# Rescheduling of the four engine programs: quantisation start-up, retention state and value matmuls, and the hand-over to the second FFN

A Trainium2 kernel in raw Bass, reviewed for correctness before it was run.

## The reference

~~~python
import numpy as np
import jax
import jax.numpy as jnp
def _softmax(x, axis=-1):
    return jax.nn.softmax(x, axis=axis)
def _gelu(x):
    return jax.nn.gelu(x, approximate=True)
def _silu(x):
    return jax.nn.silu(x)
def _sigmoid(x):
    return jax.nn.sigmoid(x)
def _layernorm(x, axis=-1, eps=1e-05):
    m = jnp.mean(x, axis=axis, keepdims=True)
    v = jnp.var(x, axis=axis, keepdims=True)
    return (x - m) / jnp.sqrt(v + eps)
def _scatter_add(tgt, idx, src, axis=0):
    return tgt.at[idx].add(src)
def _segment_sum(src, seg, n):
    return jax.ops.segment_sum(src, seg, n)
kernel_name = 'mk_macaron_d1_jaxref_r8_2306fb'
def setup_inputs(seed: int=0):
    np.random.seed(seed)
    _w = jnp.asarray
    def _L0_attn_setup():
        import jax, jax.numpy as jnp
        import numpy as np
        NHEADS = 16
        SCALE_BASE = 512.0
        EPS = 1e-05
        def _rotate_every_two(x):
            x1 = x[..., ::2]
            x2 = x[..., 1::2]
            return jnp.stack([-x2, x1], axis=-1).reshape(x.shape)
        def _xpos(x, offset=0):
            B, T, C = x.shape
            dim_scale = (jnp.arange(0, C, 2, dtype=jnp.float32) + 0.4 * C) / (1.4 * C)
            pos = jnp.arange(offset, offset + T, dtype=jnp.float32)
            scale = dim_scale[None, :] ** (pos[:, None] / SCALE_BASE)
            inv_freq = 1.0 / 10000.0 ** (jnp.arange(0, C, 2, dtype=jnp.float32) / C)
            sinusoid = pos[:, None] * inv_freq[None, :]
            sin = jnp.repeat(jnp.sin(sinusoid) * scale, 2, axis=-1)
            cos = jnp.repeat(jnp.cos(sinusoid) * scale, 2, axis=-1)
            return x * cos[None] + _rotate_every_two(x) * sin[None]
        def _decay_mask(H, T, dtype):
            gamma = 1.0 - 2.0 ** (-5.0 - jnp.arange(H, dtype=jnp.float32))
            idx = jnp.arange(T)
            diff = idx[:, None] - idx[None, :]
            exp = jnp.where(diff >= 0, diff, 0).astype(jnp.float32)
            mask = jnp.where(diff[None] >= 0, gamma[:, None, None] ** exp[None], 0.0)
            return (mask.astype(dtype), gamma)
        key = jax.random.key(seed)
        ks = jax.random.split(key, 4)
        B, T, C = (4, 128, 256)
        s = 0.02
        return {'x': jax.random.normal(ks[0], (B, T, C), dtype=jnp.float32), 'w_qkv': jax.random.normal(ks[1], (C, 3 * C), dtype=jnp.float32) * s, 'w_g': jax.random.normal(ks[2], (C, C), dtype=jnp.float32) * s, 'w_proj': jax.random.normal(ks[3], (C, C), dtype=jnp.float32) * s, 'gn_weight': jnp.ones((C,), dtype=jnp.float32), 'gn_bias': jnp.zeros((C,), dtype=jnp.float32)}
    _L0_attn_in = _L0_attn_setup()
    def _L0_ffn_setup():
        import jax, jax.numpy as jnp
        import numpy as np
        B, S, H, I = (1, 64, 256, 768)
        def _quantized_matmul(x, w, scale):
            wq = w.astype(jnp.float8_e4m3fn).astype(x.dtype)
            y = jnp.einsum('bsi,io->bso', x, wq)
            return y * scale
        key = jax.random.key(seed)
        ks = jax.random.split(key, 7)
        return {'x': jax.random.normal(ks[0], (B, S, H), dtype=jnp.float32), 'gate_w': jax.random.normal(ks[1], (H, I), dtype=jnp.float32) * 0.02, 'up_w': jax.random.normal(ks[2], (H, I), dtype=jnp.float32) * 0.02, 'down_w': jax.random.normal(ks[3], (I, H), dtype=jnp.float32) * 0.02, 'gate_scale': jax.random.uniform(ks[4], (I,), dtype=jnp.float32, minval=0.5, maxval=1.5), 'up_scale': jax.random.uniform(ks[5], (I,), dtype=jnp.float32, minval=0.5, maxval=1.5), 'down_scale': jax.random.uniform(ks[6], (H,), dtype=jnp.float32, minval=0.5, maxval=1.5)}
    _L0_ffn_in = _L0_ffn_setup()
    _d = {'L0_attn_x': _L0_attn_in['x'], 'L0_attn_w_qkv': _L0_attn_in['w_qkv'], 'L0_attn_w_g': _L0_attn_in['w_g'], 'L0_attn_w_proj': _L0_attn_in['w_proj'], 'L0_attn_gn_weight': _L0_attn_in['gn_weight'], 'L0_attn_gn_bias': _L0_attn_in['gn_bias'], 'L0_ffn_gate_w': _L0_ffn_in['gate_w'], 'L0_ffn_up_w': _L0_ffn_in['up_w'], 'L0_ffn_down_w': _L0_ffn_in['down_w'], 'L0_ffn_gate_scale': _L0_ffn_in['gate_scale'], 'L0_ffn_up_scale': _L0_ffn_in['up_scale'], 'L0_ffn_down_scale': _L0_ffn_in['down_scale']}
    _x0 = _d['L0_attn_x']
    _d['L0_attn_x'] = jax.random.normal(jax.random.fold_in(jax.random.key(seed), 1), (1, 1024, 256), dtype=_x0.dtype)
    del _x0
    return _d
def reference(L0_attn_x, L0_attn_w_qkv, L0_attn_w_g, L0_attn_w_proj, L0_attn_gn_weight, L0_attn_gn_bias, L0_ffn_gate_w, L0_ffn_up_w, L0_ffn_down_w, L0_ffn_gate_scale, L0_ffn_up_scale, L0_ffn_down_scale):
    def _L0_attn_ref(x, w_qkv, w_g, w_proj, gn_weight, gn_bias):
        import jax, jax.numpy as jnp
        import numpy as np
        NHEADS = 16
        SCALE_BASE = 512.0
        EPS = 1e-05
        def _rotate_every_two(x):
            x1 = x[..., ::2]
            x2 = x[..., 1::2]
            return jnp.stack([-x2, x1], axis=-1).reshape(x.shape)
        def _xpos(x, offset=0):
            B, T, C = x.shape
            dim_scale = (jnp.arange(0, C, 2, dtype=jnp.float32) + 0.4 * C) / (1.4 * C)
            pos = jnp.arange(offset, offset + T, dtype=jnp.float32)
            scale = dim_scale[None, :] ** (pos[:, None] / SCALE_BASE)
            inv_freq = 1.0 / 10000.0 ** (jnp.arange(0, C, 2, dtype=jnp.float32) / C)
            sinusoid = pos[:, None] * inv_freq[None, :]
            sin = jnp.repeat(jnp.sin(sinusoid) * scale, 2, axis=-1)
            cos = jnp.repeat(jnp.cos(sinusoid) * scale, 2, axis=-1)
            return x * cos[None] + _rotate_every_two(x) * sin[None]
        def _decay_mask(H, T, dtype):
            gamma = 1.0 - 2.0 ** (-5.0 - jnp.arange(H, dtype=jnp.float32))
            idx = jnp.arange(T)
            diff = idx[:, None] - idx[None, :]
            exp = jnp.where(diff >= 0, diff, 0).astype(jnp.float32)
            mask = jnp.where(diff[None] >= 0, gamma[:, None, None] ** exp[None], 0.0)
            return (mask.astype(dtype), gamma)
        B, T, C = x.shape
        H = NHEADS
        D = C // H
        qkv = x @ w_qkv
        q, k, v = jnp.split(qkv, 3, axis=-1)
        q = _xpos(q, offset=0)
        k = _xpos(k, offset=0)
        q = q.reshape(B, T, H, D).transpose(0, 2, 1, 3)
        k = k.reshape(B, T, H, D).transpose(0, 2, 1, 3)
        v = v.reshape(B, T, H, D).transpose(0, 2, 1, 3)
        mask, _ = _decay_mask(H, T, x.dtype)
        scores = jnp.einsum('bhtd,bhsd->bhts', q, k) * D ** (-0.5)
        scores = scores * mask[None]
        y = jnp.einsum('bhts,bhsd->bhtd', scores, v)
        yg = y.transpose(0, 2, 1, 3).reshape(B * T, H, D)
        mu = jnp.mean(yg, axis=-1, keepdims=True)
        var = jnp.var(yg, axis=-1, keepdims=True)
        yn = (yg - mu) / jnp.sqrt(var + EPS)
        yn = yn.reshape(B * T, C) * gn_weight[None] + gn_bias[None]
        yn = yn.reshape(B, T, C)
        out = jax.nn.silu(x @ w_g) * yn
        return out @ w_proj
    def _L0_ffn_ref(x, gate_w, up_w, down_w, gate_scale, up_scale, down_scale):
        import jax, jax.numpy as jnp
        import numpy as np
        B, S, H, I = (1, 64, 256, 768)
        def _quantized_matmul(x, w, scale):
            wq = w.astype(jnp.float8_e4m3fn).astype(x.dtype)
            y = jnp.einsum('bsi,io->bso', x, wq)
            return y * scale
        gate = jax.nn.silu(_quantized_matmul(x, gate_w, gate_scale))
        up = _quantized_matmul(x, up_w, up_scale)
        fuse = gate * up
        return _quantized_matmul(fuse, down_w, down_scale)
    x = L0_attn_x
    x = x + 0.5 * _L0_ffn_ref(_layernorm(x, axis=-1), L0_ffn_gate_w, L0_ffn_up_w, L0_ffn_down_w, L0_ffn_gate_scale, L0_ffn_up_scale, L0_ffn_down_scale)
    x = x + _L0_attn_ref(_layernorm(x, axis=-1), L0_attn_w_qkv, L0_attn_w_g, L0_attn_w_proj, L0_attn_gn_weight, L0_attn_gn_bias)
    x = x + 0.5 * _L0_ffn_ref(_layernorm(x, axis=-1), L0_ffn_gate_w, L0_ffn_up_w, L0_ffn_down_w, L0_ffn_gate_scale, L0_ffn_up_scale, L0_ffn_down_scale)
    return x
_drawn_inputs = setup_inputs
def setup_inputs(seed=0):
    import zlib
    import numpy as np
    out = dict(_drawn_inputs(seed))
    spreads = {'L0_attn_gn_weight': (1.0, 0.6), 'L0_attn_gn_bias': (0.0, 0.8)}
    factors = {'L0_ffn_gate_scale': 5.296, 'L0_ffn_up_scale': 6.146, 'L0_ffn_down_scale': 5.964}
    for name, (base, spread) in spreads.items():
        noise = np.random.default_rng([zlib.crc32(name.encode()), seed]).standard_normal(out[name].shape)
        drawn = base * np.exp(spread * noise) if base else spread * noise
        out[name] = jnp.asarray(drawn.astype(out[name].dtype))
    for name, factor in factors.items():
        out[name] = (out[name] * factor).astype(out[name].dtype)
    return out
~~~

## The kernel before

This version passed the check below.

Parts that the change does not touch are left out, as marked.

~~~python
from contextlib import ExitStack
import numpy as np
import concourse.bass as bass
from concourse import mybir
F32, F32R, F16, U32 = mybir.dt.float32, mybir.dt.float32r, mybir.dt.float16, mybir.dt.uint32
ALU = mybir.AluOpType
ACT = mybir.ActivationFunctionType
AX = mybir.AxisListType
P = 128
T, C, I = 1024, 256, 768
H, D = 16, 16
NT = T // P
KC = C // P
NI = I // P
TH = 4
GT = TH * P
NG = NT // TH
HG = 4
EPS = 1e-5
EXP_BITS, HALF_BIT = 0x7F800000, 0x00400000
LIFT = 2.0 ** 20
GRID_MIN = 1.5 * 2.0 ** -6
W_SCALE = 1.125 * 2.0 ** 119
H_SCALE = 2.0 ** -90
F_SCALE = 2.0 ** -60
GRID_SLOTS = 3
X_ROOTS = 3
NORM_ON_ACT = [0, 1, 2, 3, 4, 5, 6, 7]
CUTS = [0, 128, 384, 768]
PIECES = [(m, a, b) for a, b in zip(CUTS, CUTS[1:]) for m in ("gate", "up")] + [("down", 0, 3), ("down", 3, 6)]
SUB_ON_POOL = [0, 1, 2, 4, 5, 6, 7]
def subs(n):
    on_pool = sum(q < n for q in SUB_ON_POOL)
    return n - on_pool, on_pool
PRODUCTS = ([(g, i) for g in range(NG) for i in range(3)] + [(g, i) for g in range(NG) for i in range(3, NI)]
            + [(g, i) for g in range(NG, 2 * NG) for i in range(NI)])
PIECES_NEEDED = [2, 4, 4, 6, 6, 6]
REST_ON_POOL = [3, 4, 9, 10]
FUSE_SLOTS = 4
SG_SLOTS = 4
WARM_UP = 3
def rests(n):
    on_pool = sum(j < n for j in REST_ON_POOL)
    return n - on_pool, on_pool
def norms(n):
    on_act = sum(t < n for t in NORM_ON_ACT)
    return n - on_act, on_act
def products_until(g, i):
    return PRODUCTS.index((g, i)) + 1
def rotation_table():
    f = np.float32
    dim_scale = (np.arange(0, C, 2, dtype=f) + f(0.4 * C)) / f(1.4 * C)
    pos = np.arange(T, dtype=f)
    scale = dim_scale[None, :] ** (pos[:, None] / f(512.0))
    inv_freq = f(1.0) / f(10000.0) ** (np.arange(0, C, 2, dtype=f) / f(C))
    angle = pos[:, None] * inv_freq[None, :]
    cos = (np.cos(angle) * scale).astype(np.float64)
    sin = (np.sin(angle) * scale).astype(np.float64)
    head = np.arange(C // 2) * 2 // D
    log_gamma = np.log1p(-(2.0 ** (-5.0 - head)))
# ... lines 61 to 69 left out
def macaron(nc, x, w_qkv, w_g, w_proj, gn_w, gn_b, gate_w, up_w, down_w, gate_s, up_s, down_s,
            rotation_t, mask_t, out):
    with ExitStack() as ctx:
        def sb(name, shape, dt=F32):
            return ctx.enter_context(nc.sbuf_tensor(name, shape, dt))
        def sem(name):
            return ctx.enter_context(nc.semaphore(name))
# ... lines 77 to 106 left out
        rot = sb("rot", [P, 2, 2 * C])
        qT = sb("qT", [P, 2, KC, P])
        qM = sb("qM", [P, KC, 2, P])
        kT = sb("kT", [P, KC, P])
        v2 = sb("v2", [P, 2, H, 2 * D])
        sc = sb("sc", [P, HG, KC, 2, P])
        kvm = sb("kvm", [P, KC, P])
        state = sb("state", [P, 2, KC, P])
        yT = sb("yT", [P, 2, KC, P])
        wsum = sb("wsum", [P, KC, H])
# ... lines 117 to 143 left out
        bank = [ctx.enter_context(nc.psum_tensor(f"bank{i}", [P, 512], F32)) for i in range(8)]
        turn = [(bank[0], bank[1])] * 2 + [(bank[1], bank[2]), (bank[5], bank[6])]
        pairs = [[(bank[2], bank[3]), (bank[4], bank[5])], [(bank[1], bank[2]), (bank[3], bank[4])]]
        downs = [bank[6], bank[7]] * TH + [bank[i] for i in (7, 0, 7, 0, 7, 0, 5, 6)]
        b_y, b_qk, b_vg = bank[0][:, 0:C], bank[1], bank[2]
        b_kv = bank[2][:, 0:KC * 2 * D]
        b_sc = bank[3:7]
# ... lines 151 to 169 left out
        down_done, yd_done, x1_done, out_done = (sem(n) for n in ("down_done", "yd_done", "x1_done", "out_done"))
        h2_done, qk_done, rc_done, rs_done, rot_done, vg_done, v_done, sg_done = (
            sem(n) for n in ("h2_done", "qk_done", "rc_done", "rs_done", "rot_done", "vg_done", "v_done", "sg_done"))
        qk_turned, qk_copied, qT_copied = (sem(n) for n in ("qk_turned", "qk_copied", "qT_copied"))
        sc_done, sc_masked, y_done, kv_done, kvm_done, state_done = (
            sem(n) for n in ("sc_done", "sc_masked", "y_done", "kv_done", "kvm_done", "state_done"))
        yT_done, y_turned, wsum_done, wv_done, gd_done, gsq_done, gvar_done, gve_done, grstd_done, gn_done = (
            sem(n) for n in ("yT_done", "y_turned", "wsum_done", "wv_done", "gd_done", "gsq_done", "gvar_done", "gve_done",
                             "grstd_done", "gn_done"))
        gn_turned, ga_done, go_done, proj_done, x2_done = (
# ... lines 180 to 222 left out
        def _(pool):
            def subtract(q):
                pool.wait_ge(added, q + 1)
                pool.tensor_tensor(packed(grid, q), piece(raws[PIECES[q][0]], q), packed(grid, q),
                                   ALU.subtract).then_inc(sub_pool, 1)
            def roots(i):
                a, b = root_groups[i]
# ... lines 230 to 233 left out
            def rest_f(j):
                pool.wait_ge(fhi_done, j + 1)
                g, i = PRODUCTS[j]
                pool.tensor_tensor(flo[:, g % NG, i, :], fuse[:, j % FUSE_SLOTS, :], fhi[:, g % NG, i, :].bitcast(F32),
                                   ALU.subtract).then_inc(flo_pool, 1)
            def add_down(t):
                pool.wait_ge(yd_done, t + 1)
                pool.tensor_tensor(x1[:, t, :], yd[:, t % 2, :], xt[:, t, :], ALU.add).then_inc(x1_done, 1)
            def group_roots(c):
                pool.wait_ge(gvar_done, c + 1)
                if c >= 1:
                    pool.wait_ge(grstd_done, c)
                pool.tensor_scalar(gve[:, :], gvar[:, :], 1.0 / D, EPS, ALU.mult, ALU.add).then_inc(gve_done, 1)
                pool.wait_ge(gve_done, c + 1)
                if c >= 2:
                    pool.wait_ge(gn_done, c - 1)
                pool.tensor_tensor(grstd[:, c % 2], gve[:, :], neg_half[:, :], ALU.pow).then_inc(grstd_done, 1)
            def add_state(c):
                pool.wait_ge(kvm_done, c + 1)
                if c >= 2:
                    pool.wait_ge(state_done, c - 1)
                    pool.wait_ge(gn_done, c - 1)
                pool.wait_ge(y_done, c)
                pool.tensor_tensor(state[:, (c + 1) % 2], state[:, c % 2], kvm[:, :, :], ALU.add).then_inc(state_done, 1)
            pool.memset(neg_half[:, :], -0.5).then_inc(const_done, 1)
            pool.memset(v2[:, :, :, :], 0.0).then_inc(v_zero, 1)
            pool.wait_ge(const_done, 1)
            roots(0)
            roots(1)
            subtract(0)
            subtract(1)
            subtract(2)
            roots(2)
            subtract(4)
            subtract(5)
            rest_f(3)
            subtract(6)
            rest_f(4)
            subtract(7)
            rest_f(9)
            add_down(0)
            add_down(1)
            roots(X_ROOTS)
            roots(X_ROOTS + 1)
            rest_f(10)
            add_down(2)
            add_down(3)
            roots(X_ROOTS + 2)
            roots(X_ROOTS + 3)
            add_down(4)
            add_down(5)
            add_down(6)
            add_down(7)
            roots(X_ROOTS + 4)
            add_state(1)
            for c in range(2, 5):
                group_roots(c - 2)
                roots(X_ROOTS + c + 3)
                add_state(c)
# ... lines 293 to 304 left out
        def _(act):
            def to_weights(q):
                if q in SUB_ON_POOL:
                    act.wait_ge(sub_pool, subs(q + 1)[1])
                else:
# ... lines 310 to 312 left out
            def norm_act(n):
# ... lines 314 to 316 left out
                nc.scalar.activation(h[:, n % TH, :], xt[:, n, :], ACT.Identity, scale=rstd[:, n:n + 1],
                                     bias=shift[:, n:n + 1]).then_inc(h_act, 1)
            def negative_ident():
                act.wait_ge(ident_in, 16)
                nc.scalar.activation(minus[:, :], ident, ACT.Copy, scale=-1.0 / H_SCALE).then_inc(minus_done, 1)
            def low_h(g, k):
# ... lines 323 to 325 left out
                nc.scalar.activation(hlo[:, k, g % NG, :], turn[g][k][:, :], ACT.Copy, scale=H_SCALE).then_inc(hlo_done, 1)
            def turned_vectors():
                act.wait_ge(vec_turned, 1)
                nc.scalar.activation(vec[:, 0:NI], bank[7][:, 0:NI], ACT.Copy, scale=1.0 / (W_SCALE * H_SCALE))
# ... lines 330 to 332 left out
            def half_scale():
                act.wait_ge(ds_in, 16)
                nc.scalar.activation(ds[:, :], ds[:, :], ACT.Copy, scale=0.5 / (W_SCALE * F_SCALE)).then_inc(ds_done, 1)
            def split_h(g, k):
                act.wait_ge(turned, (g if g < NG else g + NG) * TH + TH)
                if g >= NG:
# ... lines 339 to 349 left out
            def split_f(j):
# ... lines 351 to 354 left out
                nc.scalar.activation(fhi[:, g % NG, i, :], fuse[:, j % FUSE_SLOTS, :], ACT.Copy).then_inc(fhi_done, 1)
            def copy_h2(c):
                act.wait_ge(turned, NT + c + 1)
                if c >= 2:
# ... lines 359 to 362 left out
            def copy_v(c):
# ... lines 364 to 369 left out
                nc.scalar.activation(v_own[c % 2], b_vg[:, 0:C].rearrange("p (a e w) -> p a e w", e=2, w=D),
                                     ACT.Copy).then_inc(v_done, 1)
                if c >= SG_SLOTS:
                    act.wait_ge(go_done, c - SG_SLOTS + 1)
                nc.scalar.activation(sg[:, c % SG_SLOTS, :, :], b_vg[:, C:2 * C].rearrange("p (k t) -> p k t", k=KC),
                                     ACT.Silu).then_inc(sg_done, 1)
            def copy_qk(c):
                act.wait_ge(qk_turned, c + 1)
                if c == 0:
# ... lines 379 to 386 left out
                if c >= 2:
                    act.wait_ge(y_done, c - 1)
                nc.scalar.activation(qT[:, c % 2], q_src, ACT.Copy).then_inc(qT_copied, 1)
            def copy_y(c):
                act.wait_ge(y_done, c + 1)
                if c >= 2:
                    act.wait_ge(y_turned, c - 1)
                nc.scalar.activation(yT[:, c % 2, :, :], b_y.rearrange("p (k t) -> p k t", k=KC),
                                     ACT.Copy).then_inc(yT_done, 1)
            def take_y(c):
                act.wait_ge(y_turned, c + 1)
                if c >= 1:
                    act.wait_ge(gvar_done, c)
                nc.scalar.activation(gsq[:, :], b_turned_y[c][:, 0:C], ACT.Square).then_inc(gsq_done, 1)
                if c >= 2:
                    act.wait_ge(gn_done, c - 1)
                nc.scalar.activation(gd[:, c % 2], b_turned_y[c][:, 0:C], ACT.Copy).then_inc(gd_done, 1)
            def affine(c):
                act.wait_ge(gn_turned, c + 1)
                if c >= 1:
                    act.wait_ge(go_done, c)
                for k in range(KC):
                    last = nc.scalar.activation(ga[:, k, :], b_gn[c][:, C + k * P:C + (k + 1) * P], ACT.Identity,
                                                scale=gnw_col[:, k:k + 1], bias=gnb_col[:, k:k + 1])
                last.then_inc(ga_done, 1)
            act.dma_start(ident, mask_t[:, 0:P]).then_inc(ident_in, 16)
            for src, at, n in ((gate_s, 0, NI), (up_s, NI, NI), (gn_w, 2 * NI, KC), (gn_b, 2 * NI + KC, KC)):
                act.dma_start(rows[at:at + n, :], src.rearrange("(i p) -> i p", p=P)).then_inc(rows_in, 16)
            act.wait_ge(const_done, 1)
            nc.scalar.activation(warm[:, :], neg_half[:, 0:1], ACT.Silu)
            norm_act(0)
            norm_act(1)
            turned_vectors()
            negative_ident()
            norm_act(2)
            norm_act(3)
            to_weights(0)
            split_h(0, 0)
            to_weights(1)
            split_h(0, 1)
            low_h(0, 0)
            low_h(0, 1)
            to_weights(2)
            silu(0)
            norm_act(4)
            norm_act(5)
            norm_act(6)
            norm_act(7)
            to_weights(3)
            split_h(1, 0)
            split_h(1, 1)
            silu(1)
            silu(2)
            to_weights(4)
            split_f(0)
            split_f(1)
            silu(3)
            silu(4)
            split_f(2)
            to_weights(5)
            silu(5)
            split_f(3)
            silu(6)
            silu(7)
            split_f(4)
            half_scale()
            split_f(5)
            to_weights(6)
            silu(8)
            split_f(6)
            silu(9)
            split_f(7)
            silu(10)
            split_f(8)
            to_weights(7)
            split_f(9)
            split_f(10)
            silu(11)
            split_f(11)
            copy_h2(0)
            copy_v(0)
            copy_h2(1)
            copy_qk(0)
            copy_v(1)
            copy_h2(2)
            copy_qk(1)
            copy_y(0)
            copy_v(2)
            copy_qk(2)
            copy_h2(3)
            take_y(0)
            copy_y(1)
            for c in range(2, 5):
                copy_h2(c + 2)
                copy_v(c + 1)
                affine(c - 2)
                copy_qk(c + 1)
                take_y(c - 1)
                copy_y(c)
            copy_h2(7)
            copy_v(6)
            affine(3)
            copy_qk(6)
            take_y(4)
            copy_y(5)
            copy_v(7)
            copy_qk(7)
            affine(4)
            copy_y(6)
            c, j0 = NT - 1, NG * NI
            take_y(c - 2)
            split_h(2, 0)
            split_h(2, 1)
            low_h(2, 0)
            low_h(2, 1)
            take_y(c - 1)
            copy_y(c)
            take_y(c)
            silu(j0)
            affine(c - 2)
            silu(j0 + 1)
            affine(c - 1)
            silu(j0 + 2)
            split_f(j0)
            affine(c)
            silu(j0 + 3)
            split_f(j0 + 1)
            split_f(j0 + 2)
            silu(j0 + 4)
            split_h(3, 0)
            split_h(3, 1)
            silu(j0 + 5)
            split_f(j0 + 3)
            silu(j0 + 6)
            split_f(j0 + 4)
            split_f(j0 + 5)
# ... lines 523 to 534 left out
        def _(dve):
            def grid_step(q):
# ... lines 537 to 539 left out
                dve.tensor_scalar(packed(grid, q).bitcast(U32), piece(raws[PIECES[q][0]], q).bitcast(U32),
                                  EXP_BITS, HALF_BIT, ALU.bitwise_and, ALU.bitwise_or).then_inc(exp_done, 1)
            def grid_clip(q):
                dve.wait_ge(exp_done, q + 1)
                dve.tensor_scalar(packed(grid, q), packed(grid, q), GRID_MIN, LIFT, ALU.max, ALU.mult).then_inc(clip_done, 1)
            def grid_add(q):
                dve.wait_ge(clip_done, q + 1)
                w = piece(raws[PIECES[q][0]], q)
                dve.tensor_tensor(w, w, packed(grid, q), ALU.add).then_inc(added, 1)
            def subtract(q):
                dve.wait_ge(added, q + 1)
                dve.tensor_tensor(packed(grid, q), piece(raws[PIECES[q][0]], q), packed(grid, q),
                                  ALU.subtract).then_inc(sub_dve, 1)
            def shift_rows(g):
                a, b = root_groups[g]
                dve.wait_ge(rstd_done, g + 1)
                dve.scalar_tensor_tensor(out=shift[:, a:b], in0=mv[:, a:b, 0], scalar=-1.0, in1=rstd[:, a:b],
                                         op0=ALU.mult, op1=ALU.mult).then_inc(shift_done, 1)
            def tile_stats(n):
# ... lines 559 to 565 left out
                dve.bn_stats(stats[:, n, :], src[:, n % NT, :]).then_inc(stats_done, 1)
            def mean_var(n):
                dve.wait_ge(stats_done, n + 1)
                dve.bn_aggr(mv[:, n, :], stats[:, n, :]).then_inc(aggr_done, 1)
            def norm_stats(a, b):
                for n in range(a, b):
                    tile_stats(n)
                for n in range(a, b):
                    mean_var(n)
            def norm_tile(n):
                dve.wait_ge(rstd_done, roots_until(n))
# ... lines 577 to 579 left out
                dve.tensor_scalar(h[:, n % TH, :], src[:, n % NT, :], mv[:, n, 0:1], rstd[:, n:n + 1],
                                  ALU.subtract, ALU.mult).then_inc(h_done, 1)
            def norm(a, b):
                for n in range(a, b):
                    norm_tile(n)
            def rest_h(g, k):
# ... lines 586 to 588 left out
                dve.scalar_tensor_tensor(out=hlo[:, k, g % NG, :], in0=turn[g][k][:, :], scalar=H_SCALE,
                                         in1=hhi[:, k, g % NG, :].bitcast(F32), op0=ALU.mult,
                                         op1=ALU.subtract).then_inc(hlo_done, 1)
            def fuse_up(j):
                dve.wait_ge(up_done, j + 1)
# ... lines 594 to 605 left out
            def rest_f(j):
# ... lines 607 to 610 left out
                dve.tensor_tensor(flo[:, g % NG, i, :], fuse[:, j % FUSE_SLOTS, :], fhi[:, g % NG, i, :].bitcast(F32),
                                  ALU.subtract).then_inc(flo_dve, 1)
            def scale_down(d):
                dve.wait_ge(down_done, d + 1)
# ... lines 615 to 636 left out
            def rotate(c):
# ... lines 638 to 643 left out
                ro = rot[:, c % 2, :].rearrange("p (i e) -> p i e", e=2)
                dve.tensor_tensor(ro[:, :, 0], rc2[:, :, 0], rs2[:, :, 1], ALU.subtract).then_inc(rot_done, 1)
                dve.tensor_tensor(ro[:, :, 1], rc2[:, :, 1], rs2[:, :, 0], ALU.add).then_inc(rot_done, 1)
            def mask_scores(c, r):
# ... lines 648 to 653 left out
            def mask_kv(c):
# ... lines 655 to 657 left out
                if c >= 2:
                    dve.wait_ge(state_done, c - 1)
                dst = kvm[:, :, :] if c else state[:, 1]
                dve.tensor_tensor(dst.rearrange("p k (r w) -> p k r w", r=HG),
                                  b_kv.rearrange("p (k w) -> p k w", k=KC).unsqueeze(2).to_broadcast([P, KC, HG, 2 * D]),
                                  own.rearrange("p (r w) -> p r w", r=HG).unsqueeze(1).to_broadcast([P, KC, HG, 2 * D]),
                                  ALU.mult).then_inc(kvm_done, 1)
            def per_head(t):
                return t.rearrange("p (h d) -> p h d", h=H)
# ... lines 667 to 674 left out
                last.then_inc(wv_done, 1)
            def group_var(c):
                dve.wait_ge(gsq_done, c + 1)
                if c >= 1:
                    dve.wait_ge(gve_done, c)
                dve.tensor_reduce(gvar[:, :], per_head(gsq[:, :]), AX.X, ALU.add).then_inc(gvar_done, 1)
            def group_norm(c):
                dve.wait_ge(grstd_done, c + 1)
                dve.wait_ge(gd_done, c + 1)
                if c >= 1:
                    dve.wait_ge(gn_turned, c)
                dve.tensor_tensor(per_head(gn[:, :]), per_head(gd[:, c % 2]),
                                  grstd[:, c % 2].unsqueeze(2).to_broadcast([P, H, D]), ALU.mult).then_inc(gn_done, 1)
            def gated(c):
                dve.wait_ge(ga_done, c + 1)
                dve.wait_ge(sg_done, c + 1)
                if c >= 1:
                    dve.wait_ge(proj_done, c)
                dve.tensor_tensor(go[:, :, :], ga[:, :, :], sg[:, c % SG_SLOTS, :, :], ALU.mult).then_inc(go_done, 1)
            def add_proj(c):
                dve.wait_ge(proj_done, c + 1)
                dve.tensor_tensor(x1[:, c, :], b_gn[c][:, C:2 * C], x1[:, c, :], ALU.add).then_inc(x2_done, 1)
            tile_stats(0)
            tile_stats(1)
            mean_var(0)
            mean_var(1)
            tile_stats(2)
            tile_stats(3)
            mean_var(2)
            grid_step(0)
            shift_rows(0)
            mean_var(3)
            grid_step(1)
            grid_clip(0)
            grid_clip(1)
            grid_step(2)
            grid_add(0)
            shift_rows(1)
            grid_clip(2)
            grid_add(1)
            grid_add(2)
            grid_step(3)
            tile_stats(4)
            tile_stats(5)
            mean_var(4)
            tile_stats(6)
            tile_stats(7)
            mean_var(5)
            mean_var(6)
            mean_var(7)
            grid_clip(3)
            grid_step(4)
            grid_add(3)
            shift_rows(2)
            subtract(3)
            fuse_up(0)
            grid_clip(4)
            grid_step(5)
            grid_add(4)
            rest_h(1, 0)
            rest_h(1, 1)
            fuse_up(1)
            grid_clip(5)
            fuse_up(2)
            grid_add(5)
            rest_f(0)
            fuse_up(3)
            fuse_up(4)
            grid_step(6)
            rest_f(1)
            grid_clip(6)
            rest_f(2)
            fuse_up(5)
            grid_add(6)
            grid_step(7)
            fuse_up(6)
            fuse_up(7)
            grid_clip(7)
            grid_add(7)
            rest_f(5)
            fuse_up(8)
# ... lines 756 to 762 left out
            tile_stats(NT)
            mean_var(NT)
            tile_stats(NT + 1)
            mean_var(NT + 1)
            norm_tile(NT)
            scale_down(2)
# ... lines 769 to 772 left out
            tile_stats(NT + 2)
            mean_var(NT + 2)
            center_values()
            rotate_parts(0)
# ... lines 777 to 779 left out
            norm_tile(NT + 2)
            mean_var(11)
            norm_tile(11)
            scale_down(5)
# ... lines 784 to 798 left out
            tile_stats(12)
            mean_var(12)
            mask_kv(1)
            norm_tile(12)
# ... lines 803 to 828 left out
            rotate_parts(7)
            mean_var(16)
            mask_kv(5)
            mean_var(17)
            tile_stats(18)
            gated(3)
            group_var(4)
            rotate(7)
            mask_scores(6, 0)
            mean_var(18)
            mask_scores(6, 1)
            mask_scores(6, 2)
# ... lines 841 to 844 left out
            norm_tile(16)
            mean_var(19)
            norm_tile(17)
            mask_kv(6)
# ... lines 849 to 862 left out
            group_norm(c - 1)
            mean_var(2 * NT + 4)
            gated(c - 2)
            fuse_up(j0)
# ... lines 867 to 871 left out
            rest_f(j0)
            mean_var(2 * NT + 5)
            gated(c)
            add_proj(c - 1)
# ... lines 876 to 878 left out
            tile_stats(2 * NT + 7)
            mean_var(2 * NT + 6)
            mean_var(2 * NT + 7)
            norm_tile(2 * NT + 4)
            norm_tile(2 * NT + 5)
# ... lines 884 to 924 left out
        def _(pe):
            def keep_busy(n):
                for _ in range(n):
                    pe.matmul(bank[6][:, 0:C], zeros[:, 0:P], zeros[:, 0:C], start=True, stop=True)
            def turn_h(g):
                n0 = (g if g < NG else g + NG) * TH
                if g == 1:
                    pe.wait_ge(hlo_done, KC)
                if g == 2:
                    pe.wait_ge(rs_done, NT)
                    pe.wait_ge(sg_done, NT)
                    pe.wait_ge(kvm_done, NT - 1)
                if g == 3:
                    pe.wait_ge(gd_done, NT)
                    pe.wait_ge(x2_done, NT - 1)
                for t in range(TH):
# ... lines 941 to 946 left out
                    for k in range(KC):
                        mm = pe.matmul(turn[g][k][:, t * P:(t + 1) * P], h[:, (n0 + t) % TH, k * P:(k + 1) * P], ident,
                                       is_transpose=True, start=(t == 0), stop=True, skip_group_check=True)
                    mm.then_inc(turned, 1)
            def take_high(g, k):
                pe.wait_ge(minus_done, 1)
                pe.wait_ge(hhi_done, KC * g + k + 1)
                pe.matmul(turn[g][k][:, :], minus[:, :], hhi[:, k, g % NG, :], start=False, stop=True,
                          skip_group_check=True).then_inc(high_taken, 1)
            def first_gate_up():
                for half in (hhi, hlo):
# ... lines 958 to 1027 left out
            def project_qk(c):
# ... lines 1029 to 1037 left out
                mm.then_inc(qk_done, 1)
            def project_vg(c):
                pe.wait_ge(h2_done, c + 1)
                if c == 0:
# ... lines 1042 to 1046 left out
                if c >= 2:
                    pe.wait_ge(kvm_done, c - 1)
                for k in range(KC):
                    pe.matmul(b_vg[:, 0:C], h2[:, c % 2, k, :], wqkv[:, k, 2 * C:3 * C], start=(k == 0), stop=(k == KC - 1))
                for m in range(KC):
                    for k in range(KC):
                        mm = pe.matmul(b_vg[:, C + m * P:C + (m + 1) * P], wg[:, k, m * P:(m + 1) * P],
                                       h2[:, c % 2, k, :], start=(k == 0), stop=(k == KC - 1))
                mm.then_inc(vg_done, 1)
            def turn_qk(c):
                pe.wait_ge(rot_done, 2 * (c + 1))
                if c == 0:
                    pe.wait_ge(fuse_done, NG * NI)
                else:
                    pe.wait_ge(sc_masked, HG * (c - 1) + 1)
                for a in range(2 * KC):
                    mm = pe.transpose(b_qkT[:, a * P:(a + 1) * P], rot[:, c % 2, a * P:(a + 1) * P], ident)
                mm.then_inc(qk_turned, 1)
            def scores(c):
                pe.wait_ge(qk_copied, c + 1)
                pe.wait_ge(qT_copied, c + 1)
                pe.wait_ge(h2_done, min(c + 2, NT))
                if c == 0:
                    pe.wait_ge(fuse_done, NG * NI)
                    pe.wait_ge(yd_done, NT - 1)
                else:
                    pe.wait_ge(sc_masked, HG * c)
                for k in range(KC):
                    for r in range(HG):
                        at = slice(r * 2 * D, (r + 1) * 2 * D)
                        mm = pe.matmul(b_sc[r][:, k * C:(k + 1) * C], kT[at, k, :],
                                       qM[at, k].rearrange("p m t -> p (m t)"), start=True, stop=True)
                mm.then_inc(sc_done, 1)
            def values(c):
                pe.wait_ge(v_done, c + 1)
                if c >= 1:
                    pe.wait_ge(yT_done, c)
                    pe.wait_ge(qT_copied, c + 1)
                    pe.wait_ge(kvm_done, 1)
                if c >= 2:
                    pe.wait_ge(state_done, c - 1)
                if c >= 1:
                    for k in range(KC):
                        pe.matmul(b_y[:, k * P:(k + 1) * P], state[:, c % 2, k, :], qT[:, c % 2, k, :], start=(k == 0), stop=False,
                                  skip_group_check=True)
                if c < NT - 1:
                    update_state(c)
                for k in range(KC):
                    for r in range(HG):
                        if k == 0:
                            pe.wait_ge(sc_masked, c * HG + r + 1)
                        for m in range(2):
                            hd = (k * HG + r) * 2 + m
                            mm = pe.matmul(b_y[r * 2 * D:(r + 1) * 2 * D, k * P:(k + 1) * P], v2[:, c % 2, hd, :],
                                           sc[:, r, k, m, :], start=(c == 0 and m == 0), stop=(m == 1), skip_group_check=True)
                mm.then_inc(y_done, 1)
            def update_state(c):
                pe.wait_ge(rot_done, 2 * (c + 1))
                pe.wait_ge(sg_done, c + 2)
                for k in range(KC):
                    for r in range(HG):
                        a = k * HG + r
                        mm = pe.matmul(b_kv[r * 2 * D:(r + 1) * 2 * D, k * 2 * D:(k + 1) * 2 * D],
                                       rot[:, c % 2, C + a * 2 * D:C + (a + 1) * 2 * D], v_own[c % 2][:, a],
                                       start=True, stop=True)
                mm.then_inc(kv_done, 1)
            def turn_y(c):
                pe.wait_ge(yT_done, c + 1)
                if c == 0:
                    pe.wait_ge(yd_done, NT)
                elif c == NT - 1:
                    pe.wait_ge(sc_masked, HG * NT)
                elif c == NT - 2:
                    pe.wait_ge(gd_done, c)
                    pe.wait_ge(ga_done, c - 1)
                    pe.wait_ge(x2_done, c - 2)
                else:
                    pe.wait_ge(ga_done, c)
                    if c >= 2:
                        pe.wait_ge(x2_done, c - 1)
                for k in range(KC):
                    mm = pe.transpose(b_turned_y[c][:, k * P:(k + 1) * P], yT[:, c % 2, k, :], ident)
                mm.then_inc(y_turned, 1)
            def turn_gn(c):
                pe.wait_ge(gn_done, c + 1)
                if c == NT - 1:
                    pe.wait_ge(yT_done, NT)
                elif c == NT - 2:
                    pe.wait_ge(sc_masked, HG * NT)
# ... lines 1136 to 1140 left out
                mm.then_inc(gn_turned, 1)
            def project_out(c):
                pe.wait_ge(go_done, c + 1)
                if c == 0:
# ... lines 1145 to 1152 left out
            for _ in range(WARM_UP):
                pe.matmul(bank[6][:, :], zeros[:, 0:P], zeros, start=True, stop=True)
            pe.wait_ge(ident_in, 16)
            pe.wait_ge(rows_in, 16 * 4)
# ... lines 1157 to 1177 left out
            gate_up(9, ("gate",))
            gate_up(9, ("up",))
            gate_up(10, ("gate",))
            down(0, 0, NI // 2)
            gate_up(10, ("up",))
            gate_up(11, ("gate",))
            down(1, 0, NI // 2)
            down(0, NI // 2)
            down(1, NI // 2)
            gate_up(11, ("up",))
            down(2)
            down(3)
            turn_h2(0)
            down(4, 0, NI // 2)
            down(5, 0, NI // 2)
            turn_h2(1)
            project_qk(0)
            down(4, NI // 2)
            down(5, NI // 2)
            project_vg(0)
            turn_qk(0)
            down(6)
            project_qk(1)
            scores(0)
            project_vg(1)
            turn_h2(2)
            turn_qk(1)
            project_qk(2)
            values(0)
            scores(1)
            project_vg(2)
            down(7)
            turn_qk(2)
            turn_h2(3)
            turn_y(0)
            values(1)
            project_qk(3)
            scores(2)
            for c in range(2, 5):
                if c >= 3:
                    project_out(c - 3)
                project_vg(c + 1)
                turn_h2(c + 2)
                turn_qk(c + 1)
                turn_gn(c - 2)
                project_qk(c + 2)
                turn_y(c - 1)
                values(c)
                scores(c + 1)
            project_vg(6)
            turn_h2(7)
            project_out(2)
            project_qk(7)
            turn_gn(3)
            turn_qk(6)
            turn_y(4)
            values(5)
            scores(6)
            project_vg(7)
            project_out(3)
            turn_qk(7)
            turn_gn(4)
            values(6)
            turn_y(5)
            scores(7)
            c, j0 = NT - 1, NG * NI
            turn_h(2)
            turn_y(c - 1)
            take_high(2, 0)
            take_high(2, 1)
            values(c)
            project_out(c - 3)
            turn_y(c)
            gate_up(j0, ("gate",))
            turn_gn(c - 2)
            gate_up(j0, ("up",))
            gate_up(j0 + 1, ("gate",))
            gate_up(j0 + 1, ("up",))
            turn_gn(c - 1)
            project_out(c - 2)
            gate_up(j0 + 2, ("gate",))
            gate_up(j0 + 2, ("up",))
            turn_gn(c)
            project_out(c - 1)
            gate_up(j0 + 3, ("gate",))
            project_out(c)
            gate_up(j0 + 3, ("up",))
            gate_up(j0 + 4, ("gate",))
            gate_up(j0 + 4, ("up",))
            turn_h(3)
            gate_up(j0 + 5, ("gate",))
            gate_up(j0 + 5, ("up",))
            gate_up(j0 + 6, ("gate",))
            gate_up(j0 + 6, ("up",))
            gate_up(j0 + 7, ("gate",))
            gate_up(j0 + 7, ("up",))
            down(NT, 0, NI - 2)
            gate_up(j0 + 8, ("gate",))
            down(NT, NI - 2)
            gate_up(j0 + 8, ("up",))
            gate_up(j0 + 9, ("gate",))
# ... lines 1279 to 1293 left out
_INS = ["L0_attn_x", "L0_attn_w_qkv", "L0_attn_w_g", "L0_attn_w_proj", "L0_attn_gn_weight", "L0_attn_gn_bias",
        "L0_ffn_gate_w", "L0_ffn_up_w", "L0_ffn_down_w", "L0_ffn_gate_scale", "L0_ffn_up_scale", "L0_ffn_down_scale"]
def kernel(**inputs):
    import concourse.bacc as bacc
    from concourse.bass_utils import run_bass_kernel_spmd
    nc = bacc.Bacc("TRN2", target_bir_lowering=False, num_devices=1)
    given = {name: np.ascontiguousarray(inputs[name]) for name in _INS}
    given |= {"rotation": rotation_table(), "masks": masks()}
    arrays, args = {}, []
    for name, a in given.items():
        arrays[f"in_{name}"] = a
        args.append(nc.dram_tensor(f"in_{name}", a.shape, mybir.dt.from_np(a.dtype), kind="ExternalInput").ap())
    out = nc.dram_tensor("out", (1, T, C), F32, kind="ExternalOutput").ap()
# ... lines 1307 to 1310 left out
~~~

## The change

The change shortens idle stretches by reordering work that is already synchronised with semaphores. The first weight piece is subtracted on the Vector engine instead of Pool, and the early Scalar work is reordered so that the first products can start sooner. `values` is split into `apply_state`, `update_state` and the score-times-value matmuls, so that each part can be issued where its inputs are ready. Around the last chunks, `project_out`, `turn_qk` and `project_vg` are moved to fill gaps on the tensor engine.

~~~diff
--- before.py
+++ after.py
@@ -27,9 +27,9 @@
 X_ROOTS = 3
 NORM_ON_ACT = [0, 1, 2, 3, 4, 5, 6, 7]
 CUTS = [0, 128, 384, 768]
 PIECES = [(m, a, b) for a, b in zip(CUTS, CUTS[1:]) for m in ("gate", "up")] + [("down", 0, 3), ("down", 3, 6)]
-SUB_ON_POOL = [0, 1, 2, 4, 5, 6, 7]
+SUB_ON_POOL = [1, 2, 4, 5, 6, 7]
 def subs(n):
     on_pool = sum(q < n for q in SUB_ON_POOL)
     return n - on_pool, on_pool
 PRODUCTS = ([(g, i) for g in range(NG) for i in range(3)] + [(g, i) for g in range(NG) for i in range(3, NI)]
@@ -259,9 +259,8 @@
             pool.memset(v2[:, :, :, :], 0.0).then_inc(v_zero, 1)
             pool.wait_ge(const_done, 1)
             roots(0)
             roots(1)
-            subtract(0)
             subtract(1)
             subtract(2)
             roots(2)
             subtract(4)
@@ -413,20 +412,20 @@
             for src, at, n in ((gate_s, 0, NI), (up_s, NI, NI), (gn_w, 2 * NI, KC), (gn_b, 2 * NI + KC, KC)):
                 act.dma_start(rows[at:at + n, :], src.rearrange("(i p) -> i p", p=P)).then_inc(rows_in, 16)
             act.wait_ge(const_done, 1)
             nc.scalar.activation(warm[:, :], neg_half[:, 0:1], ACT.Silu)
+            negative_ident()
             norm_act(0)
             norm_act(1)
-            turned_vectors()
-            negative_ident()
             norm_act(2)
             norm_act(3)
             to_weights(0)
             split_h(0, 0)
+            split_h(0, 1)
             to_weights(1)
-            split_h(0, 1)
             low_h(0, 0)
             low_h(0, 1)
+            turned_vectors()
             to_weights(2)
             silu(0)
             norm_act(4)
             norm_act(5)
@@ -466,10 +465,10 @@
             copy_h2(0)
             copy_v(0)
             copy_h2(1)
             copy_qk(0)
+            copy_h2(2)
             copy_v(1)
-            copy_h2(2)
             copy_qk(1)
             copy_y(0)
             copy_v(2)
             copy_qk(2)
@@ -488,10 +487,10 @@
             affine(3)
             copy_qk(6)
             take_y(4)
             copy_y(5)
+            copy_qk(7)
             copy_v(7)
-            copy_qk(7)
             affine(4)
             copy_y(6)
             c, j0 = NT - 1, NG * NI
             take_y(c - 2)
@@ -700,19 +699,20 @@
             mean_var(1)
             tile_stats(2)
             tile_stats(3)
             mean_var(2)
+            mean_var(3)
             grid_step(0)
             shift_rows(0)
-            mean_var(3)
+            grid_clip(0)
+            grid_add(0)
+            shift_rows(1)
+            subtract(0)
             grid_step(1)
-            grid_clip(0)
             grid_clip(1)
             grid_step(2)
-            grid_add(0)
-            shift_rows(1)
+            grid_add(1)
             grid_clip(2)
-            grid_add(1)
             grid_add(2)
             grid_step(3)
             tile_stats(4)
             tile_stats(5)
@@ -1076,22 +1076,19 @@
                         at = slice(r * 2 * D, (r + 1) * 2 * D)
                         mm = pe.matmul(b_sc[r][:, k * C:(k + 1) * C], kT[at, k, :],
                                        qM[at, k].rearrange("p m t -> p (m t)"), start=True, stop=True)
                 mm.then_inc(sc_done, 1)
+            def apply_state(c):
+                pe.wait_ge(yT_done, c)
+                pe.wait_ge(qT_copied, c + 1)
+                pe.wait_ge(kvm_done, 1)
+                if c >= 2:
+                    pe.wait_ge(state_done, c - 1)
+                for k in range(KC):
+                    pe.matmul(b_y[:, k * P:(k + 1) * P], state[:, c % 2, k, :], qT[:, c % 2, k, :], start=(k == 0), stop=False,
+                              skip_group_check=True)
             def values(c):
                 pe.wait_ge(v_done, c + 1)
-                if c >= 1:
-                    pe.wait_ge(yT_done, c)
-                    pe.wait_ge(qT_copied, c + 1)
-                    pe.wait_ge(kvm_done, 1)
-                if c >= 2:
-                    pe.wait_ge(state_done, c - 1)
-                if c >= 1:
-                    for k in range(KC):
-                        pe.matmul(b_y[:, k * P:(k + 1) * P], state[:, c % 2, k, :], qT[:, c % 2, k, :], start=(k == 0), stop=False,
-                                  skip_group_check=True)
-                if c < NT - 1:
-                    update_state(c)
                 for k in range(KC):
                     for r in range(HG):
                         if k == 0:
                             pe.wait_ge(sc_masked, c * HG + r + 1)
@@ -1101,8 +1098,9 @@
                                            sc[:, r, k, m, :], start=(c == 0 and m == 0), stop=(m == 1), skip_group_check=True)
                 mm.then_inc(y_done, 1)
             def update_state(c):
                 pe.wait_ge(rot_done, 2 * (c + 1))
+                pe.wait_ge(v_done, c + 1)
                 pe.wait_ge(sg_done, c + 2)
                 for k in range(KC):
                     for r in range(HG):
                         a = k * HG + r
@@ -1203,14 +1201,17 @@
             turn_h2(2)
             turn_qk(1)
             project_qk(2)
             values(0)
+            update_state(0)
             scores(1)
             project_vg(2)
             down(7)
             turn_qk(2)
             turn_h2(3)
             turn_y(0)
+            apply_state(1)
+            update_state(1)
             values(1)
             project_qk(3)
             scores(2)
             for c in range(2, 5):
@@ -1221,33 +1222,40 @@
                 turn_qk(c + 1)
                 turn_gn(c - 2)
                 project_qk(c + 2)
                 turn_y(c - 1)
+                apply_state(c)
+                update_state(c)
                 values(c)
                 scores(c + 1)
             project_vg(6)
             turn_h2(7)
             project_out(2)
             project_qk(7)
             turn_gn(3)
             turn_qk(6)
+            apply_state(5)
             turn_y(4)
+            update_state(5)
             values(5)
             scores(6)
-            project_vg(7)
             project_out(3)
             turn_qk(7)
+            project_vg(7)
             turn_gn(4)
+            apply_state(6)
             values(6)
+            update_state(6)
             turn_y(5)
             scores(7)
             c, j0 = NT - 1, NG * NI
             turn_h(2)
             turn_y(c - 1)
+            apply_state(c)
+            project_out(c - 3)
             take_high(2, 0)
             take_high(2, 1)
             values(c)
-            project_out(c - 3)
             turn_y(c)
             gate_up(j0, ("gate",))
             turn_gn(c - 2)
             gate_up(j0, ("up",))
~~~

## The check

The check is the build for the chip, then a run in the instruction-level simulator with its race detector on. The run must end, and the outputs must be finite and agree with the reference within bounds. The ways it can end:

A. it passes
B. a data race: two accesses to the same memory (SBUF, PSUM or DRAM) that nothing orders, a PSUM bank conflict among them
C. a semaphore race: a wait that different increments can meet, or an increment or clear that is not ordered with a wait and can change what the wait sees
D. deadlock or hang: instructions wait on each other for ever, whether the build finds the cycle, the simulator stops, or the run times out
E. NaN or inf turns up in an output or on the way
F. wrong values: finite, but they differ from the reference by more than the check allows
G. a read of memory that was never written or still holds another tile's data, or an access out of bounds
H. the build refuses the kernel: no space, an operand or instruction that the hardware rules do not allow, or a check of the builder such as low-precision accumulation
I. the chip stops the program with an error

## The review, before the run

**Start-up, safe.** With `SUB_ON_POOL = [1, 2, 4, 5, 6, 7]`, `subs` gives `sub_dve` 1 for piece 0 and 2 for piece 3. Pool's counts run 1 to 6 in issue order. DVE issues `subtract(0)` after `grid_add(0)` and waits `added >= 1`. It comes before `grid_step(3)`, the next user of grid slot 0. `shift_rows(1)` needs Pool's `roots(1)`, whose last input, `mean_var(3)`, now comes earlier. `split_h(0, 1)` has the same `turned` wait as `split_h(0, 0)`, so putting it before `to_weights(1)` closes no cycle.

**`turned_vectors` after `low_h(0, 1)`.** Bank 7 is next written by a `down`, which depends on later `silu` work. `silu(0)` reads `vec`, written on the same engine. The old path through `hlo_done` and the gate product no longer orders that read, so `silu` needs its own wait. That line is not shown.

**`values` split, safe on what is visible.**
- `apply_state(c)` keeps `yT_done >= c`, `qT_copied >= c+1` and the state waits. It opens `b_y` in bank 0; `update_state` (bank 2), `turn_y(4)` (bank 7 by its waits) and `take_high` (banks 1 and 2) do not clear those bits.
- `add_state(c)` waits `y_done >= c`, which still covers `apply_state(c-1)`.
- `update_state` gains `v_done >= c+1`, and its `sg_done >= c+2` protects bank 2.
- For c=0, `y_done` no longer covers `update_state(0)`. `project_vg(2)` waits `kvm_done >= 1`, so `vg_done` orders `copy_v(2)` after it.
- For c=0 and c=6, `values` now precedes `update_state`. DVE must therefore mask all four score groups before `mask_kv`; the visible part for c=6 fits that.

**Middle swaps, safe.** `copy_h2(2)` before `copy_v(1)` needs `turn_h2(2)`, which precedes `update_state(0)` on PE. `turn_qk(7)` before `project_vg(7)` matches `copy_qk(7)` before `copy_v(7)`, and nothing earlier needs `sg_done` 8.

**Least trusted: `project_out(c - 3)` before `take_high(2, 0)`, with c=7.**
- `project_out(4)` writes `b_gn[4][:, C:2 * C]`. The waits in `turn_y` on `ga_done` and `x2_done` show that the normal `b_turned_y` and `b_gn` share one bank. Banks 0 to 6 are taken by y, qk, vg/kv and scores, so it is bank 7.
- `turn_y(6)` has just filled bank 7, and `take_y(6)` reads it twice on ScalarE. The Trainium skill's PSUM page makes a PE write beside a ScalarE read of one bank and quadrant a collision even on disjoint columns.
- In the old order nothing visible places `take_y(6)` before `project_out(4)`. `values(7)` waits on `copy_y(6)`, `copy_qk(7)`, `state_done` and the masks. `gated(4)` needs `affine(4)`, the Silu of `copy_v(4)` and `project_out(3)`. A version that passed a race check must therefore wait in the unseen body of `project_out`, most likely for `gd_done >= 7`.
- The Scalar program is unchanged here: `split_h(2, 0)`, `split_h(2, 1)`, `low_h(2, 0)`, `low_h(2, 1)`, then `take_y(c - 1)`, which is `take_y(6)`. `low_h(2, k)` reads the bank after `take_high` has subtracted the high part, so it must wait on `high_taken`.
- The old PE order issued both `take_high` calls first, so such a wait could be met. Now PE would stand at `project_out(4)` waiting for `take_y(6)`. ACT would stand at `low_h(2, 0)` waiting for `take_high(2, 0)`, which sits behind `project_out(4)`. That is a closed cycle.
- If the unseen wait is only `gd_done >= 6`, the new order itself puts the projection before `take_y(6)` and the program goes through. `add_proj(4)` would then read bank 7 unordered against `take_y(6)`.

Numerics and shapes are unchanged: the same matmuls run with the same start flags.

Chances: A 0.27, B 0.10, C 0.02, D 0.56, E 0.01, F 0.02, G 0.01, H 0.01, I 0.00.

Forecast: D

## The result

The version deadlocked.

~~~text
DeadlockException: Deadlock detected!
simulate(): machine quiescent with 5 timeline(s) still parked — deadlock:
  core 0 I-1219: parked on SemWait { wait: SyncWait { sync_type: semaphore, id: 177, ant_name: Some("gsq_done"), wait_mode: sem_ge_imm, wait_value: Some(7), wait_reg: None }, receive_overhead_ns: 11 }
  core 0 I-2403: parked on SemWait { wait: SyncWait { sync_type: semaphore, id: 176, ant_name: Some("gd_done"), wait_mode: sem_ge_imm, wait_value: Some(7), wait_reg: None }, receive_overhead_ns: 12 }
  core 0 I-246: parked on SemWait { wait: SyncWait { sync_type: semaphore, id: 178, ant_name: Some("gvar_done"), wait_mode: sem_ge_imm, wait_value: Some(7), wait_reg: None }, receive_overhead_ns: 8 }
  core 0 I-584: parked on SemWait { wait: SyncWait { sync_type: semaphore, id: 130, ant_name: Some("high_taken"), wait_mode: sem_ge_imm, wait_value: Some(3), wait_reg: None }, receive_overhead_ns: 4 }
  core 0 I-75: parked on SemWait { wait: SyncWait { sync_type: semaphore, id: 154, ant_name: Some("out_done"), wait_mode: sem_ge_imm, wait_value: Some(1), wait_reg: None }, receive_overhead_ns: 0 }
  Core 0: ACT waits for PE, PE waits for ACT.
  Core 0: ACT is stuck at I-584 (EventSemaphore, just before kernel.py:325): high_taken (Sem130) is 2 and must be >= 3. PE I-2408 (Matmult, kernel.py:954) would add 1, but comes 4 instructions after I-2403, where PE is stuck; 1 more instruction would add to it.
  Core 0: PE is stuck at I-2403 (EventSemaphore, just before kernel.py:1147): gd_done (Sem176) is 6 and must be >= 7. ACT I-593 (Activation, kernel.py:402) would add 1, but comes 6 instructions after I-584, where ACT is stuck; 1 more instruction would add to it.
  Core 0: DVE is stuck at I-1219 (EventSemaphore, just before kernel.py:679): gsq_done (Sem177) is 6 and must be >= 7. ACT I-591 (Activation, kernel.py:399) would add 1, but comes 5 instructions after I-584, where ACT is stuck; 1 more instruction would add to it.
  Core 0: PL is stuck at I-246 (EventSemaphore, just before kernel.py:246): gvar_done (Sem178) is 6 and must be >= 7. DVE I-1220 (TensorReduce, kernel.py:679) would add 1, but comes 1 instruction after I-1219, where DVE is stuck; 1 more instruction would add to it.
  Core 0: SP is stuck at I-75 (DMACopy, kernel.py:220): out_done (Sem154) is 0 and must be >= 1. DVE I-1364 (TensorTensor, kernel.py:623) would add 1, but comes 82 instructions after I-1219, where DVE is stuck; 7 more instructions would add to it.
~~~

## The repair

A later version passed the same check. Against the failing version:

~~~diff
--- before.py
+++ after.py
@@ -1245,22 +1245,22 @@
             apply_state(6)
             values(6)
             update_state(6)
             turn_y(5)
             scores(7)
             c, j0 = NT - 1, NG * NI
             turn_h(2)
             turn_y(c - 1)
             apply_state(c)
-            project_out(c - 3)
             take_high(2, 0)
             take_high(2, 1)
             values(c)
+            project_out(c - 3)
             turn_y(c)
             gate_up(j0, ("gate",))
             turn_gn(c - 2)
             gate_up(j0, ("up",))
             gate_up(j0 + 1, ("gate",))
             gate_up(j0 + 1, ("up",))
             turn_gn(c - 1)
             project_out(c - 2)
             gate_up(j0 + 2, ("gate",))
~~~

## Which parts matter

Each of these was run through the same check:

- only the part of the repair at lines 1254 to 1254 (from `project_out(c - 3)`) of the failing version: deadlocked, as before
- only the part of the repair at lines 1258 to 1258 (from `turn_y(c)`) of the failing version: deadlocked, as before

## Why

The fault is the place of one call in the tensor engine's program. The change moved `project_out(c - 3)` ahead of the two `take_high` calls, with `c, j0 = NT - 1, NG * NI`, so c is 7 and the call is `project_out(4)`.

The program orders after the change are:

- PE: `turn_h(2)`, `turn_y(6)`, `apply_state(7)`, `project_out(4)`, `take_high(2, 0)`, `take_high(2, 1)`, `values(7)`.
- ACT: `take_y(5)`, `split_h(2, 0)`, `split_h(2, 1)`, `low_h(2, 0)`, `low_h(2, 1)`, `take_y(6)`.

On PE, the wait in `project_out(4)` comes before `take_high(2, 0)`. On ACT, the wait in `low_h(2, 0)` comes before `take_y(6)`.

PE is parked "just before kernel.py:1147", which falls in the left-out body of `project_out`. The report gives "gd_done (Sem176) is 6 and must be >= 7". Each `take_y` adds one to `gd_done`. `take_y(0)` to `take_y(5)` have run, so the seventh increment is that of `take_y(6)`.

ACT is parked "just before kernel.py:325", the activation of `low_h`, with "high_taken (Sem130) is 2 and must be >= 3". The two increments present belong to group 0. The third is `take_high(2, 0)`, which the tool places "4 instructions after I-2403, where PE is stuck". So PE waits for ACT, and ACT waits for PE.

The other three parked engines are consequences:

- DVE waits for `gsq_done` 7, the first activation of `take_y(6)`, in `group_var(6)`.
- Pool waits for `gvar_done` 7, which `group_var(6)` gives.
- SP waits for `out_done`, whose increment comes later in the DVE program.

In the order before the change, both `take_high` calls preceded `project_out(4)`. `high_taken` reached 4, both `low_h` calls ran, `take_y(6)` raised `gd_done` to 7, and the projection went through.

The repair restores that order. It deletes the early call and issues `project_out(c - 3)` between `values(c)` and `turn_y(c)`. This is a cure: no wait is dropped or weakened, and the cycle no longer exists.

The two parts run alone agree with this. The insertion before `turn_y(c)` alone leaves the early call in place, so the cycle remains. The deletion alone leaves `project_out(4)` out altogether, and it deadlocked too. By reading, with one `proj_done` increment per projection, `gated(5)` then waits for `proj_done` 5. Only `project_out(5)` could supply that, and it waits for `go_done` 6 from `gated(5)`. The message of that run is not shown. Both halves of the move are needed.

The rest of the change has nothing to do with the fault. The piece 0 subtraction on DVE, the later `turned_vectors`, the `copy` swaps, the split of `values` and the early `apply_state(c)` all remain in the version that passed.

Not settled: the exact text of the two waits, which lies in lines left out, and why `project_out(4)` needs `gd_done` 7. The likely reason is that `b_gn[4]` and `b_turned_y[6]` share a bank, but their definitions are not shown.

## On a chip

Yes, a chip would hang in the same way: PE keeps its matmuls in program order, ACT runs its stream in order, and each waits for a semaphore that only the other can raise, behind its own wait. This rests on the code and the tool's counts; the Trainium skill's page "Debugging Trainium Hangs" lists an unsatisfiable set of semaphore waits as a cause of kernel hangs. No run on a chip is shown.

## The review in hindsight

The review was right in both the letter and the place. The deciding step was to ask what had ordered `take_y(6)` before `project_out(4)` in the version that passed. Finding nothing visible, it inferred a hidden wait, "most likely for `gd_done >= 7`", and laid that wait against the unchanged Scalar order, where `low_h(2, 0)` precedes `take_y(6)`. The tool reported exactly `gd_done` at 6 needing 7 and `high_taken` at 2 needing 3.

The hidden wait was a conjecture, and the review said so by stating the other outcome if it were only `gd_done >= 6`. Its argument that the shared bank is bank 7 is not confirmed by the run, which shows the wait but not the bank.

Its open doubt about `turned_vectors` after `low_h(0, 1)` did not turn into a failure, since the version that passed keeps that order.

## What to carry to other kernels

When a call that contains a wait is moved earlier on an in-order engine, list every increment it now stands in front of, and check whether the engine it waits for needs one of them first. Here the moved call stood before `take_high`, and ACT needed `high_taken` before it could reach the `take_y` that raises `gd_done`. If part of a function cannot be seen, ask which ordering the passing version needed. That can reveal the hidden wait and its value.
